# A change to a kernel

A Trainium2 kernel in raw Bass. Each change is traced through the code before it is run; then its result is given, and at the end why.

## The inputs

From the reference program:

~~~python
kernel_name = 'mk_seq_preln_d1_jaxref_r8_ae5e54'
~~~

The reference program's inputs, by name, type and shape:

~~~text
L0_attn_x: float32 [4, 512, 128]
L0_attn_Wd_q_w: float32 [128, 64]
L0_attn_Wd_q_b: float32 [64]
L0_attn_Wu_q_w: float32 [64, 128]
L0_attn_Wu_q_b: float32 [128]
L0_attn_Wq_r_w: float32 [64, 128]
L0_attn_Wq_r_b: float32 [128]
L0_attn_Wk_r_w: float32 [128, 128]
L0_attn_Wk_r_b: float32 [128]
L0_attn_Wd_kv_w: float32 [128, 64]
L0_attn_Wd_kv_b: float32 [64]
L0_attn_Wu_k_w: float32 [64, 128]
L0_attn_Wu_k_b: float32 [128]
L0_attn_Wu_v_w: float32 [64, 128]
L0_attn_Wu_v_b: float32 [128]
L0_attn_Wo_w: float32 [128, 128]
L0_attn_Wo_b: float32 [128]
L0_ffn_Wr: float32 [128, 64]
L0_ffn_br: float32 [64]
L0_ffn_Wup: float32 [64, 128, 32]
L0_ffn_bup: float32 [64, 32]
L0_ffn_Wgate: float32 [64, 128, 32]
L0_ffn_bgate: float32 [64, 32]
L0_ffn_Wdown: float32 [64, 32, 128]
L0_ffn_bdown: float32 [64, 128]
~~~

## The kernel

This version passes the check below. Parts that the changes do not touch are left out, as marked.

~~~python
from contextlib import ExitStack
import concourse.bass as bass
from concourse import mybir
F32 = mybir.dt.float32
BF16 = mybir.dt.bfloat16
I32 = mybir.dt.int32
ALU = mybir.AluOpType
ACT = mybir.ActivationFunctionType
AX = mybir.AxisListType.X
P = 128
B, S, D = 4, 512, 128
NT = S // P
H, HD = 16, 8
LAT = 64
E, HE = 64, 32
GRP, TOPK = 64, 16
TOK = B * S
BUDGET = TOK // GRP * TOPK
HALF = TOK // 2
NB = HALF // GRP
RUN = S // 2
NE = E * HE // P
EPT = P // HE
SCALE = 1.0 / float(H + LAT + LAT) ** 0.5
EPS = 1e-5
QROWS = 48
MROWS = 2
KST = QROWS + MROWS
NPRE, NPOST = 9, 7
NQ = 4
UQ = 2 * NT
NQUAD = B * NQ
ST_LAG = 28
PV_LAG = 5
PT = 8
SORT = [(m, d) for m in (2 ** k for k in range(1, 11)) for d in [0] + [m >> j for j in range(2, 11) if m >> j]]
STAGES_RUN = sum(m <= 256 for m, _ in SORT)
STAGES_PAIR = sum(m <= 512 for m, _ in SORT)
SLOTS = 16 * NQUAD + ST_LAG + 2 * PV_LAG + 2
EARLY = 3 * NE
EARLY_FIRST, EARLY_DIGIT, EARLY_COUNT = 30, 1, 2
DIRECT = 5
DIGITS = 8
WD, WKR, WKRS, WR, WO = 0, 128, 256, 384, 448
WUQ, WQR, WQRS = 0, 128, 256
WUK, WUV = 0, 128
CBD, CCQ, CAQ, CBQ, CCK, CAK, CBK, CUP, CGT = 0, 1, 2, 3, 4, 5, 6, 7, 23
KID, KCOS, KSIN = 0, 128, 640
KTRI, KBLK, KH01, KPAIR, KOTHER, KNEXT, KONE = 0, 128, 256, 384, 512, 640, 768
KEND = 896
def pre_base(b):
    return b * NPRE + max(b - 2, 0) * NPOST
def post_base(b):
    return min(b + 3, B) * NPRE + b * NPOST
def pre_slot(b, k):
    return 64 * (b - 1) + 8 + 3 * k if b else k - NPRE
POST_AT = [34, 37, 40, 43, 51, 54, 61]
def post_slot(b, k):
    return 64 * (b + 1) + POST_AT[k]
def nat_use(n):
    return n + max(0, (n + 12) // 16 - 1)
def mt_use(g):
    return min(16 * (g + 1) + 4, 16 * NQUAD) + g
def build(nc, x, wa, wb, cols, rows, wup, wgate, wdown, bdown, trig, cst, selc, kdig, out):
    ctx = ExitStack()
    with ctx:
        def sb(name, shape, dt=F32):
            return ctx.enter_context(nc.sbuf_tensor(name, shape, dt))
        def sem(name):
            return ctx.enter_context(nc.semaphore(name))
        parts_dram = nc.dram_tensor("parts_dram", (B, 2, 2, 3 * 8, 8 * S), BF16, kind="Internal").ap()
# ... lines 72 to 84 left out
        ident = trig_s[:, KID:KID + P]
        identb = sb("identb", [P, P], BF16)
        cosT, sinT = trig_s[:, KCOS:KCOS + S], trig_s[:, KSIN:KSIN + S]
        xin = sb("xin", [P, B, NT, P])
# ... lines 89 to 99 left out
        qst = sb("qst", [P, 2, 8, S], BF16)
        kst = sb("kst", [P, 2, 8, S], BF16)
        vaug = sb("vaug", [P, 2, NT, H, 32])
        mx = sb("mx", [P, 2, NT, 4])
# ... lines 104 to 117 left out
        other = pt_f[:, 0:HALF]
        kst_f = kst[:, :, :, :].rearrange("p a h t -> p (a h t)")
        fsp = kst_f[:, 0:3 * HALF].rearrange("p (c t) -> p c t", c=3)
        msf = kst_f[0:E, 3 * HALF:3 * HALF + 2 * TOK].bitcast(F32)
# ... lines 122 to 132 left out
        one = sb("one", [P, 16])
# ... lines 134 to 141 left out
        def tiles(flat, first, count):
            return [flat[:, S * k:S * k + S] for k in range(first, first + count)]
# ... lines 144 to 153 left out
        bank = [ctx.enter_context(nc.psum_tensor(f"bank{i}", [P, 512], F32)) for i in range(2)]
        stp = ctx.enter_context(nc.psum_tensor("stp", [P, 2, 2, S], F32))
        obank = ctx.enter_context(nc.psum_tensor("obank", [P, S], F32))
        misc = ctx.enter_context(nc.psum_tensor("misc", [P, 512], F32))
# ... lines 158 to 162 left out
        misc_filled = sem("misc_filled")
        misc_free = sem("misc_free")
        xn_ready = sem("xn_ready")
        var_ready = sem("var_ready")
# ... lines 167 to 205 left out
        def pre_bank(b, k):
            if b:
                return misc[:, :]
            return (misc[:, :], bank[0][:, :], bank[1][:, :], stp[:, 0, 0], stp[:, 0, 1], stp[:, 1, 0],
                    stp[:, 1, 1], obank[:, :], misc[:, :])[k]
        block = ctx.enter_context(nc.Block())
        def h2(q, g1):
            return 4 * (q // 2) + 2 * g1 + q % 2
        @block.sync
        def _(sp):
# ... lines 216 to 225 left out
            def stack(b):
                for a in range(2):
# ... lines 228 to 232 left out
                    if b < 2:
                        sp.wait_ge(vzero, 1)
                    if b >= 2 and a == 0:
                        sp.wait_ge(st_filled, 32 * (b - 1))
                    for hp in range(2):
                        for r0, reps in ((0, 3), (24, 2), (40, 1)):
# ... lines 239 to 243 left out
                            else:
                                part = 3 - reps
                                src = parts_dram[b, 1, hp, 8 * part:8 * part + 8]
                                sp.dma_start(kst[r:r + 8 * reps, b % 2],
                                             src.unsqueeze(0).broadcast_to([reps, 8, 8 * S]))\
                                  .then_inc(stacks_ready[b % 2], 16)
            def mrows(g):
                b, q = divmod(g, NQ)
                sp.wait_ge(nat_free, mt_use(g) + 1)
                for p in range(MROWS):
                    for hp in range(2):
                        a = h2(q, 0)
                        r, m = 64 * hp + QROWS + p, 4 * p + 2 * hp
                        sp.dma_start(qst[r:r + 1, b % 2, a:a + 3:2, :], mts[m:m + 2, g % 2, :])\
                          .then_inc(mrows_ready[g % 2], 16)
            stack(0)
            for b in range(B):
                for q in range(NQ):
                    if q == 2 and b + 1 < B:
                        stack(b + 1)
                    mrows(NQ * b + q)
# ... lines 265 to 287 left out
        def _(pool):
            steps = [0]
            def link(ins):
                steps[0] += 1
                ins.then_inc(pool_step, 1)
                pool.wait_ge(pool_step, steps[0])
            def rsqrt(k):
                pool.wait_ge(var_ready, k + 1)
                pool.tensor_tensor(rstd[:, :], vare[:, :], half_neg[:, :], ALU.pow).then_inc(rstd_ready, 1)
            link(pool.memset(half_neg[:, :], -0.5))
            rsqrt(0)
            pool.wait_ge(loaded_w, 96)
            pool.tensor_copy(identb[:, :], ident).then_inc(consts_ready, 1)
            pool.memset(vaug[:, :, :, :, :], 0.0).then_inc(pool_step, 1)
            steps[0] += 1
            pool.memset(kst[:, :, :, :], 1.0).then_inc(vzero, 1)
            pool.wait_ge(pool_step, steps[0])
            v = vaug[:, :, :, :, :].rearrange("p a k (f j) c -> p (a k f) j c", j=2)
            for j in range(2):
                pool.memset(v[:, :, j, 16 * j + 8:16 * j + 9], 1.0).then_inc(vzero, 1)
            def split(b):
                for a in range(2):
                    pool.wait_ge(misc_free, pre_base(b) + 5 + 3 * a)
                    link(pool.tensor_tensor(rope[:, a, 2], rope[:, a, 2], rope[:, a, 1], ALU.add))
                    pool.wait_ge(parts_stored[b - 1], 64)
                    link(pool.tensor_copy(parts[:, a, 0], rope[:, a, 2]))
                    link(pool.tensor_tensor(rope[:, a, 1], rope[:, a, 2], parts[:, a, 0], ALU.subtract))
                    link(pool.tensor_copy(parts[:, a, 1], rope[:, a, 1]))
                    pool.tensor_tensor(parts[:, a, 2], rope[:, a, 1], parts[:, a, 1], ALU.subtract)\
                        .then_inc(parts_ready, 1)
            def residual(b):
                pool.wait_ge(loaded_x[b], 16)
                if b:
                    pool.wait_ge(misc_free, post_base(b - 1) + 4)
                pool.tensor_tensor(xbo[:, :, :], xin[:, b],
                                   rows_s[:, 128:256].unsqueeze(1).broadcast_to([P, NT, P]), ALU.add)\
                    .then_inc(xbo_ready, 1)
            k = 1
# ... lines 326 to 339 left out
            pool.tensor_copy(sel_s[:, :], selc_s[0:96, :]).then_inc(consts_ready, 1)
            pool.wait_ge(pv_done, NT * NQUAD)
            pool.wait_ge(parts_stored[B - 1], 64)
            pool.wait_ge(misc_free, post_base(B - 1) + NPOST)
            for t in range(EARLY):
                pool.wait_ge(silu_done, t + 1)
                pool.wait_ge(gate_out, t + 1)
                pool.tensor_tensor(early_u[t], act_s[:, t % 2], u_s[:, t % 2], ALU.mult).then_inc(early_done, 1)
        @block.scalar
        def _(act):
            def pre_task(b, k):
                base = pre_base(b) + k + 1
                if k == 0:
                    act.wait_ge(misc_filled, base)
                    if b:
                        act.wait_ge(misc_free, base - 1)
                    nc.scalar.activation(xnT[:, :].rearrange("d (p i) -> d i p", i=NT),
                                         pre_bank(b, k).rearrange("d (i p) -> d i p", i=NT), ACT.Copy)\
                        .then_inc(misc_free, 1)
                if k == 1:
                    act.wait_ge(misc_filled, base)
                    nc.scalar.activation(ctT[:, :], pre_bank(b, k), ACT.Identity, bias=cols_s[:, CBD:CBD + 1])\
                        .then_inc(misc_free, 1)
            def post_task(b, k):
                base = post_base(b) + k + 1
                if k == 2:
                    act.wait_ge(misc_filled, base)
                    nc.scalar.activation(otT[:, :, :], misc[:, :], ACT.Copy).then_inc(misc_free, 1)
                if k == 4:
                    act.wait_ge(misc_filled, base)
                    nc.scalar.activation(x2T[:, S * b:S * b + S].rearrange("d (p i) -> d i p", i=NT),
                                         misc[:, :].rearrange("d (i p) -> d i p", i=NT), ACT.Copy)\
                        .then_inc(misc_free, 1)
                if k == 6:
                    act.wait_ge(misc_filled, base)
                    nc.scalar.activation(scT[:, RUN * b:RUN * b + RUN], misc[:, 0:RUN], ACT.Copy)\
                        .then_inc(misc_free, 1)
            def router_exp(b):
                act.wait_ge(logits_ready, b + 1)
                nc.scalar.activation(sc[:, :, :], sc[:, :, :], ACT.Exp).then_inc(rexp_ready, 1)
            def ffn_out(blk):
                act.wait_ge(down_done, NE * (blk + 1))
                if blk:
                    act.wait_ge(yt_filled, blk)
                nc.scalar.activation(yT, obank[:, :], ACT.Copy).then_inc(yT_ready, 1)
            for dst, src in ((trig_s[:, 0:KCOS], trig[:, 0:KCOS]), (wa_s[:, :], wa), (cols_s[:, :], cols), (wb_s[:, :], wb)):
                act.dma_start(dst, src).then_inc(loaded_w, 16)
            act.wait_ge(loaded_w, 96)
            for k in range(2):
                pre_task(0, k)
            for n in range(SLOTS + 64):
                u = (n - ST_LAG) // 2
                if (n - ST_LAG) % 2 == 0 and 0 <= u < UQ * NQUAD:
                    act.wait_ge(st_filled, u + 1)
                    if u >= PT:
                        act.wait_ge(pv_done, (u - PT) // 2 + 1)
                    nc.scalar.activation(pt[:, u % PT], stp[:, u % 2], ACT.Exp, scale=SCALE)\
                        .then_inc(exp_done, 1)
                if (n - ST_LAG) % 2 == 0 and u % UQ == 2 and (u // UQ) % 2 == 0 and 0 < u // UQ <= NQUAD:
                    g = u // UQ - 1
                    s = (g % NQ) // 2
                    act.wait_ge(pv_done, NT * (g + 1))
                    if g >= NQ:
                        act.wait_ge(misc_filled, post_base(g // NQ - 1) + s + 1)
                    nc.scalar.activation(osb[:, s], obank[:, :], ACT.Copy).then_inc(o_out, 1)
                for b in range(1, B):
                    for k in range(2):
                        if n == pre_slot(b, k):
                            pre_task(b, k)
                for b in range(B):
                    for k in (2, 4, 6):
                        if n == post_slot(b, k):
                            post_task(b, k)
                    if n == post_slot(b, 5) + 2:
                        router_exp(b)
            act.wait_ge(loaded_ffn, 112)
            act.wait_ge(pv_done, NT * NQUAD)
            for t in range(B * NE):
                n = t % NE
                act.wait_ge(up_filled, t + 1)
                if t >= 2:
                    act.wait_ge(early_done, min(t - 1, EARLY))
                if t >= EARLY + 2:
                    act.wait_ge(u_done, t - 1 - EARLY)
                nc.scalar.activation(act_s[:, t % 2], bank[t % 2][:, :], ACT.Silu,
                                     bias=cols_s[:, CUP + n:CUP + n + 1]).then_inc(silu_done, 1)
                if t < EARLY:
                    act.wait_ge(gate_filled, t + 1)
                    nc.scalar.activation(u_s[:, t % 2], stp[:, 0, t % 2], ACT.Identity,
                                         bias=cols_s[:, CGT + n:CGT + n + 1]).then_inc(gate_out, 1)
                if t == EARLY - 1:
                    for blk in range(EARLY // NE - 1):
                        ffn_out(blk)
                if t % NE == 1 and t > EARLY:
                    ffn_out(t // NE - 1)
            ffn_out(B - 1)
        @block.tensor
        def _(pe):
            def tile_w(c):
                return wa_s[:, c:c + P]
            def pre_task(b, k):
                base = pre_base(b) + k
                if b:
                    pe.wait_ge(misc_free, base)
                elif k:
                    pe.wait_ge(misc_free, min(k, 2))
                if k == 0:
                    pe.wait_ge(xn_ready, b + 1)
                    for i in range(NT):
                        last = nc.tensor.transpose(pre_bank(b, k)[:, P * i:P * i + P], xn[:, i], ident)
                elif k == 1:
                    last = nc.tensor.matmul(pre_bank(b, k), tile_w(WD), xnT[:, :], start=True, stop=True)
                elif k in (2, 3, 4):
                    c = (WQR, WQRS, WUQ)[k - 2]
                    last = nc.tensor.matmul(pre_bank(b, k), wb_s[0:64, c:c + P], ctT[0:64, :], start=True, stop=True)
                elif k in (5, 6):
                    last = nc.tensor.matmul(pre_bank(b, k), tile_w((WKR, WKRS)[k - 5]), xnT[:, :], start=True, stop=True)
                elif k == 7:
                    last = nc.tensor.matmul(pre_bank(b, k), wb_s[64:128, WUK:WUK + P], ctT[64:128, :],
                                            start=True, stop=True)
                else:
                    for i in range(NT):
                        last = nc.tensor.matmul(pre_bank(b, k)[:, P * i:P * i + P], ctT[64:128, P * i:P * i + P],
                                                wb_s[64:128, WUV:WUV + P], start=True, stop=True)
                last.then_inc(misc_filled, 1)
            def post_task(b, k):
                pe.wait_ge(misc_free, post_base(b) + k)
                if k in (0, 1):
                    pe.wait_ge(o_out, 2 * b + k + 1)
                    for i in range(NT):
                        last = nc.tensor.transpose(misc[:, P * i:P * i + P], osb[:, k, i::NT], ident)
                elif k == 2:
                    for i in range(NT):
                        last = nc.tensor.transpose(misc[:, P * i:P * i + P], ot[:, i], ident)
                elif k == 3:
                    for i in range(NT):
                        last = nc.tensor.matmul(misc[:, P * i:P * i + P], otT[:, i], tile_w(WO), start=True, stop=True)
                elif k == 4:
                    pe.wait_ge(xn2_ready, b + 1)
                    for i in range(NT):
                        last = nc.tensor.transpose(misc[:, P * i:P * i + P], xn[:, i], ident)
                elif k == 5:
                    for i in range(NT):
                        c = S * b + P * i
                        last = nc.tensor.matmul(misc[:, E * i:E * i + E], x2T[:, c:c + P], wa_s[:, WR:WR + E],
                                                start=True, stop=True)
                else:
                    pe.wait_ge(sc_ready, b + 1)
                    for i in range(NT):
                        r, c = 64 * (i // 2), P * (i % 2)
                        last = nc.tensor.matmul(misc[r:r + 64, c:c + P], sc[:, i], ident, start=True, stop=True)
                last.then_inc(misc_filled, 1)
            def nat(n):
                g, i = divmod(n, 16)
                b, q = divmod(g, NQ)
                t, g1, hp = i // 4, i // 2 % 2, i % 2
                if i == 0 and q == 0:
                    pe.wait_ge(stacks_ready[b % 2], 16 * 12 * (b // 2 + 1))
                use = nat_use(n)
                if use >= 2:
                    pe.wait_ge(nat_free, use - 1)
                r, h = 64 * hp, h2(q, g1)
                nc.tensor.matmul(bank[use % 2][:, :], qst[r:r + QROWS, b % 2, h, P * t:P * t + P],
                                 kst[r:r + QROWS, b % 2, h, :], start=True, stop=True).then_inc(nat_filled, 1)
            def max_rows(g):
                use = mt_use(g)
                pe.wait_ge(nat_free, use - 1)
                pe.wait_ge(mparts_ready, g + 1)
                o = bank[use % 2][0:4 * MROWS, 0:S // 2].bitcast(BF16)
                for t in range(NT):
                    last = nc.tensor.transpose(o[:, P * t:P * t + P],
                                               mpart[:, g % 2, t].rearrange("p a b -> p (a b)"), identb[:, :])
                last.then_inc(nat_filled, 1)
            def scores(u):
                g, k = divmod(u, UQ)
                b, q = divmod(g, NQ)
                kt, g1 = divmod(k, 2)
                if k == 0:
                    pe.wait_ge(mrows_ready[g % 2], 16 * 2 * MROWS * (g // 2 + 1))
                if u >= 2:
                    pe.wait_ge(exp_done, u - 1)
                h = h2(q, g1)
                for hp in range(2):
                    r = 64 * hp
                    last = nc.tensor.matmul(stp[:, u % 2, hp], kst[r:r + KST, b % 2, h, P * kt:P * kt + P],
                                            qst[r:r + KST, b % 2, h, :], start=True, stop=True)
                last.then_inc(st_filled, 1)
            def weigh(v):
                g, kt = divmod(v, NT)
                b, q = divmod(g, NQ)
                j = q % 2
                pe.wait_ge(exp_done, 2 * v + 2)
                if kt == 0:
                    pe.wait_ge(misc_free, pre_base(b) + NPRE)
                if kt == 0 and j == 0 and g:
                    pe.wait_ge(o_out, g // 2)
                for hp in range(2):
                    for g1 in range(2):
                        c = 32 * (2 * hp + g1)
                        last = nc.tensor.matmul(obank[c:c + 32, :], vaug[:, b % 2, kt, 8 * hp + h2(q, g1)],
                                                pt[:, (2 * v + g1) % PT, hp], start=(j == 0 and kt == 0),
                                                stop=(j == 1 and kt == NT - 1), tile_position=(0, c))
                last.then_inc(pv_done, 1)
            pe.wait_ge(loaded_w, 96)
            for k in range(NPRE):
                pre_task(0, k)
            pe.wait_ge(consts_ready, 1)
            pe.wait_ge(vzero, 3)
            for n in range(SLOTS + 64):
                if n < 16 * NQUAD:
                    nat(n)
                if n >= 16 and n % 16 == 3 and n // 16 <= NQUAD:
                    max_rows(n // 16 - 1)
                if (n - ST_LAG) % 2 == 0 and n >= ST_LAG:
                    u = (n - ST_LAG) // 2
                    if u < UQ * NQUAD:
                        scores(u)
                    if u >= PV_LAG and (u - PV_LAG) % 2 == 0 and u - PV_LAG < UQ * NQUAD:
                        weigh((u - PV_LAG) // 2)
                for b in range(1, B):
                    for k in range(NPRE):
                        if n == pre_slot(b, k):
                            pre_task(b, k)
                for b in range(B):
                    for k in range(NPOST):
                        if n == post_slot(b, k):
                            post_task(b, k)
            pe.wait_ge(loaded_ffn, 112)
            def up_gate(t):
                blk, n = divmod(t, NE)
                xb = x2T[:, S * blk:S * blk + S]
                if t >= 2:
                    pe.wait_ge(silu_done, t - 1)
                nc.tensor.matmul(bank[t % 2][:, :], wup_s[:, P * n:P * n + P], xb, start=True, stop=True)\
                    .then_inc(up_filled, 1)
                if t >= 2:
                    pe.wait_ge(gate_out, min(t - 1, EARLY))
                if t >= EARLY + 2:
                    pe.wait_ge(u_done, t - 1 - EARLY)
                nc.tensor.matmul(stp[:, 0, t % 2], wgate_s[:, P * n:P * n + P], xb, start=True, stop=True)\
                    .then_inc(gate_filled, 1)
            for t in range(EARLY_FIRST):
                up_gate(t)
            def summed(k, jobs):
                pe.wait_ge(rmat_in, k + 1)
                for c, w, mat, rhs in jobs:
                    last = nc.tensor.matmul(misc[:, c:c + w], cst_s[:, mat:mat + P], rhs, start=True, stop=True)
                last.then_inc(rmat_out, 1)
            for s in range(DIGITS):
                summed(s, [(0, 16, KONE, cnt[:, :])])
                for k in range(EARLY_DIGIT):
                    up_gate(EARLY_FIRST + s * EARLY_DIGIT + k)
            done = EARLY_FIRST + DIGITS * EARLY_DIGIT
            summed(DIGITS, [(0, 1, KONE, one[:, 0:1]), (1, NB, KTRI, eq[:, :]), (17, NB, KBLK, eq[:, :]),
                            (33, 1, KH01, one[:, 1:2])])
            pe.wait_ge(rmat_in, DIGITS + 2)
            nc.tensor.transpose(misc[0:1, 0:P], one[:, 4:5], ident).then_inc(rmat_out, 1)
            pe.wait_ge(rmat_in, DIGITS + 3)
            nc.tensor.transpose(misc[:, P:P + 1], trow[0:1, P:2 * P], ident[0:1, 0:1]).then_inc(rmat_out, 1)
            for k in range(EARLY_COUNT):
                up_gate(done + k)
            summed(DIGITS + 3, [(0, 2, KPAIR, one[:, 6:8]), (2, B, KOTHER, eqc[:, :]), (2 + B, B, KNEXT, eqc[:, :])])
            for t in range(done + EARLY_COUNT, EARLY):
                up_gate(t)
            pe.wait_ge(fsp_ready, 3)
            for k in range(B * NT):
                b, i = divmod(k, NT)
                for half in range(2):
                    r = 64 * half
                    last = nc.tensor.matmul(misc[r:r + 64, k:k + 1], ping[0][:, RUN * b + i:RUN * b + RUN:NT],
                                            cst_s[:, KBLK + r:KBLK + r + 1], start=True, stop=True)
            last.then_inc(den_done, 1)
            pe.wait_ge(loaded_ffn, 112)
            pe.wait_ge(consts_ready, 2)
            pe.wait_ge(gate_out, EARLY)
            def mask(t):
                blk, n = divmod(t, NE)
                if t >= 2:
                    pe.wait_ge(h_done, t - 1)
                if t == DIRECT:
                    pe.wait_ge(fs_ready, 16 * 14)
                if t < DIRECT:
                    for half in range(2):
                        r = 64 * half
                        for part in range(3):
                            last = nc.tensor.matmul(stp[:, 1 - half, t % 2, 0:RUN], sel_s[r:r + 32, P * n:P * n + P],
                                                    fsp[r:r + 32, part, RUN * blk:RUN * blk + RUN],
                                                    start=part == 0, stop=part == 2)
                else:
                    last = nc.tensor.matmul(stp[:, 1, t % 2], sel_s[:, P * (n % 8):P * (n % 8) + P],
                                            fs[:, n // 8, S * blk:S * blk + S], start=True, stop=True)
                last.then_inc(mask_filled, 1)
            def down(t):
                blk, n = divmod(t, NE)
                pe.wait_ge(h_done, t + 1)
                if n == 0 and blk:
                    pe.wait_ge(yT_ready, blk)
                if n == NE - 1:
                    nc.tensor.matmul(obank[:, :], bdown_s[:, :], msf[:, S * blk:S * blk + S], start=False, stop=False)
                nc.tensor.matmul(obank[:, :], wdown_s[:, n], h_s[:, t % 3], start=n == 0, stop=n == NE - 1)\
                    .then_inc(down_done, 1)
            def back(blk):
                pe.wait_ge(yT_ready, blk + 1)
                pe.wait_ge(y_ready, blk + 0) if blk else pe.wait_ge(den_done, 1)
                for i in range(NT):
                    last = nc.tensor.transpose(misc[:, P * i:P * i + P], vaug_f[:, 7, i::NT], ident)
                last.then_inc(yt_filled, 1)
            for t in range(B * NE):
                blk, n = divmod(t, NE)
                if t >= EARLY:
                    up_gate(t)
                mask(t)
                if t >= 2:
                    down(t - 2)
                if n == 5 and blk:
                    back(blk - 1)
            down(B * NE - 2)
            down(B * NE - 1)
            back(B - 1)
        @block.vector
        def _(dve):
            steps = [0]
            V = nc.vector
            def link(ins):
                steps[0] += 1
                ins.then_inc(dve_step, 1)
                dve.wait_ge(dve_step, steps[0])
            def norm_stats(src):
                for i in range(NT):
                    last = V.bn_stats(stats[:, i], src[:, i])
                link(last)
                for i in range(NT):
                    last = V.bn_aggr(mv[:, i], stats[:, i])
                link(last)
                V.tensor_scalar(vare[:, :], mv[:, :, 1], EPS, None, ALU.add).then_inc(var_ready, 1)
            def norm_apply(src, k):
                dve.wait_ge(rstd_ready, k + 1)
                for i in range(NT):
                    last = V.tensor_scalar(xn[:, i], src[:, i], mv[:, i, 0:1], rstd[:, i:i + 1],
                                           ALU.subtract, ALU.mult)
                return last
            first_norm, second_norm = (0, 1, 2, 4), (3, 5, 6, 7)
            def pre_stats(b):
                dve.wait_ge(loaded_x[b], 16)
                norm_stats(xin[:, b])
            def pre_norm(b):
                norm_apply(xin[:, b], first_norm[b]).then_inc(xn_ready, 1)
            def pre_task(b, k):
                dve.wait_ge(misc_filled, pre_base(b) + k + 1)
                if k in (2, 3, 5, 6):
                    a, c = divmod(k - 2, 3)
                    if b:
                        dve.wait_ge(parts_ready, 2 * (b - 1) + a + 1)
                    col = ((CAQ, CBQ), (CAK, CBK))[a][c]
                    V.scalar_tensor_tensor(out=rope[:, a, c], in0=pre_bank(b, k), scalar=cols_s[:, col:col + 1],
                                           in1=(cosT, sinT)[c], op0=ALU.add, op1=ALU.mult).then_inc(misc_free, 1)
                elif k in (4, 7):
                    a = (k - 4) // 3
                    col = (CCQ, CCK)[a]
                    dve.wait_ge(misc_free, pre_base(b) + k)
                    V.scalar_tensor_tensor(out=rope[:, a, 2], in0=pre_bank(b, k), scalar=cols_s[:, col:col + 1],
                                           in1=rope[:, a, 0], op0=ALU.add, op1=ALU.add).then_inc(misc_free, 1)
                elif k == 8:
                    dve.wait_ge(vzero, 3)
                    if b >= 2:
                        dve.wait_ge(pv_done, NT * NQ * (b - 1))
                    m = pre_bank(b, k).rearrange("p (k f j d) -> p (k f) j d", k=NT, j=2, d=HD)
                    bv = rows_s[:, 0:128].rearrange("p (f j d) -> p f j d", j=2, d=HD)
                    vv = vaug[:, b % 2].rearrange("p k (f j) c -> p k f j c", j=2)
                    mm = pre_bank(b, k).rearrange("p (k f j d) -> p k f j d", k=NT, j=2, d=HD)
                    for j in range(2):
                        last = V.tensor_tensor(vv[:, :, :, j, 16 * j:16 * j + HD], mm[:, :, :, j, :],
                                               bv[:, :, j, :].unsqueeze(1).broadcast_to([P, NT, H // 2, HD]), ALU.add)
                        if j == 0:
                            link(last)
                    last.then_inc(misc_free, 1)
            def split_first(a):
                link(V.tensor_tensor(rope[:, a, 2], rope[:, a, 2], rope[:, a, 1], ALU.add))
                link(V.tensor_copy(parts[:, a, 0], rope[:, a, 2]))
                link(V.tensor_tensor(rope[:, a, 1], rope[:, a, 2], parts[:, a, 0], ALU.subtract))
                link(V.tensor_copy(parts[:, a, 1], rope[:, a, 1]))
                V.tensor_tensor(parts[:, a, 2], rope[:, a, 1], parts[:, a, 1], ALU.subtract).then_inc(parts_ready, 1)
            def post_task(b, k):
                if k in (0, 1, 3, 5):
                    dve.wait_ge(misc_filled, post_base(b) + k + 1)
                if k in (0, 1):
                    m = misc[:, :].rearrange("p (r c) -> p r c", c=16)
                    link(V.reciprocal(rden[:, k], m[:, :, 8]))
                    V.tensor_tensor(ot[:, :, 64 * k:64 * k + 64].rearrange("p i (r d) -> p i r d", d=HD),
                                    misc[:, :].rearrange("p (i r c) -> p i r c", i=NT, c=16)[:, :, :, 0:HD],
                                    rden[:, k].rearrange("p (i r) -> p i r", i=NT)
                                    .unsqueeze(3).broadcast_to([P, NT, 8, HD]), ALU.mult).then_inc(misc_free, 1)
                elif k == 3:
                    dve.wait_ge(xbo_ready, b + 1)
                    V.tensor_tensor(x2[:, b], misc[:, :].rearrange("p (i d) -> p i d", d=P), xbo[:, :, :], ALU.add)\
                        .then_inc(misc_free, 1)
                    dve.wait_ge(misc_free, post_base(b) + k + 1)
                    norm_stats(x2[:, b])
                elif k == 5:
                    V.tensor_tensor(sc[:, :, :], misc[:, 0:NT * E].rearrange("p (i e) -> p i e", e=E),
                                    rows_s[:, 256:320].unsqueeze(1).broadcast_to([P, NT, E]), ALU.add)\
                        .then_inc(misc_free, 1)
                    dve.wait_ge(misc_free, post_base(b) + k + 1)
                    link(V.tensor_reduce(srow[:, 0], sc[:, :, :], AX, ALU.max))
                    V.tensor_tensor(sc[:, :, :], sc[:, :, :], srow[:, 0].unsqueeze(2).broadcast_to([P, NT, E]),
                                    ALU.subtract).then_inc(logits_ready, 1)
            def router_norm(b):
                dve.wait_ge(rexp_ready, b + 1)
                link(V.tensor_reduce(srow[:, 1], sc[:, :, :], AX, ALU.add))
                link(V.reciprocal(srow[:, 2], srow[:, 1]))
                V.tensor_tensor(sc[:, :, :], sc[:, :, :], srow[:, 2].unsqueeze(2).broadcast_to([P, NT, E]),
                                ALU.mult).then_inc(sc_ready, 1)
            def row_max(n):
                g, i = divmod(n, 16)
                t, c = i // 4, 2 * (i % 2) + i // 2 % 2
                use = nat_use(n)
                dve.wait_ge(nat_filled, use + 1)
                V.tensor_reduce(mx[:, g % 2, t, c:c + 1], bank[use % 2][:, :], AX, ALU.max).then_inc(nat_free, 1)
            def max_parts(g):
                dve.wait_ge(nat_free, nat_use(16 * g + 15) + 1)
                if g >= 2:
                    dve.wait_ge(nat_filled, mt_use(g - 2) + 1)
                m = mx[:, g % 2]
                link(V.tensor_scalar(mpart[:, g % 2, :, 0], m, -1.0, None, ALU.mult))
                V.scalar_tensor_tensor(out=mpart[:, g % 2, :, 1], in0=m, scalar=-1.0, in1=mpart[:, g % 2, :, 0],
                                       op0=ALU.mult, op1=ALU.subtract).then_inc(mparts_ready, 1)
            def max_rows(g):
                use = mt_use(g)
                dve.wait_ge(nat_filled, use + 1)
                if g >= 2:
                    dve.wait_ge(mrows_ready[g % 2], 32 * MROWS * (g // 2))
                V.tensor_copy(mts[:, g % 2, :], bank[use % 2][0:4 * MROWS, 0:S // 2].bitcast(BF16))\
                    .then_inc(nat_free, 1)
            def exchange(top_d, low_d, top_s, low_s):
                V.tensor_tensor(top_d, top_s, low_s, ALU.max)
                link(V.tensor_tensor(low_d, top_s, low_s, ALU.min))
# ... lines 776 to 788 left out
            def sort_b(b, ks):
                dve.wait_ge(misc_free, post_base(b) + NPOST)
                for k in ks:
                    sort_stage(k, RUN * b, RUN * b + RUN)
            def merge(b2, ks):
                for k in ks:
                    sort_stage(k, S * (b2 - 1), S * b2)
            pre_stats(0)
            pre_norm(0)
            dve.wait_ge(loaded_w, 96)
            for k in range(2, NPRE):
                pre_task(0, k)
                if k in (4, 7):
                    dve.wait_ge(misc_free, k + 1)
                    split_first(k // 7)
            for n in range(SLOTS + 64):
                if n < 16 * NQUAD:
                    row_max(n)
                if n % 16 == 15 and n // 16 < NQUAD:
                    max_parts(n // 16)
                if n >= 16 and n % 16 == 3 and n // 16 <= NQUAD:
                    max_rows(n // 16 - 1)
                for b in range(B - 1):
# ... lines 812 to 816 left out
                for b in range(1, B):
                    if n == pre_slot(b, 0) - 4:
                        pre_stats(b)
                    if n == pre_slot(b, 0) - 2:
                        pre_norm(b)
                    for k in range(2, NPRE):
                        if n == pre_slot(b, k) + 1:
                            pre_task(b, k)
# ... lines 825 to 854 left out
            def ask():
                asks[0] += 1
                V.engine_nop().then_inc(rmat_in, 1)
                dve.wait_ge(rmat_out, asks[0])
            for s in range(DIGITS):
                link(V.tensor_tensor(cand[:, :], kdig_s[:, s], prefix[:, :].broadcast_to([P, 16]), ALU.bitwise_or))
                link(V.tensor_tensor(ge[:, :, :], gsum[:, :].unsqueeze(1).broadcast_to([P, 16, NB]),
                                     cand[:, :].bitcast(F32).unsqueeze(2).broadcast_to([P, 16, NB]), ALU.is_ge))
                link(V.tensor_reduce(cnt[:, :], ge[:, :, :], AX, ALU.add))
                ask()
                link(V.scalar_tensor_tensor(out=pick[:, :], in0=misc[:, 0:16], scalar=float(BUDGET),
                                            in1=cand[:, :].bitcast(F32), op0=ALU.is_ge, op1=ALU.mult))
                link(V.tensor_reduce(prefix[:, :].bitcast(F32), pick[:, :], AX, ALU.max))
# ... lines 868 to 870 left out
            ask()
            link(V.tensor_copy(rt[:, 0:34], misc[:, 0:34]))
            V.tensor_scalar(one[:, 2:3], rt[:, 0:1], -1.0, float(BUDGET), ALU.mult, ALU.add)
            link(V.tensor_tensor_scan(gr[:, 0], rt[:, 17:33], rt[:, 17:33], 0.0, ALU.add, ALU.max))
# ... lines 875 to 884 left out
            ask()
            link(V.tensor_copy(trow[:, 0:P], misc[0:1, 0:P]))
            for k in range(2):
                last = V.tensor_tensor(trow[:, P + E * k:P + E * k + E], trow[:, 0:E], trow[:, E:P], ALU.min)
            link(last)
            ask()
            link(V.tensor_copy(one[:, 5:6], misc[:, P:P + 1]))
            V.tensor_scalar(ping[0][:, :], scT[:, :], one[:, 5:6], None, ALU.is_gt, ALU.add, accum_out=one[:, 6:7])
            link(V.tensor_scalar(ping[1][:, :], scT[:, :], one[:, 5:6], None, ALU.is_equal))
            link(V.tensor_reduce(eqc[:, :], ping[1][:, :].rearrange("p (b t) -> p b t", b=B), AX, ALU.add))
            ask()
            link(V.tensor_copy(rt[:, 0:2 + 2 * B], misc[:, 0:2 + 2 * B]))
            link(V.scalar_tensor_tensor(out=one[:, 9:10], in0=rt[:, 1:2], scalar=float(GRP), in1=rt[:, 0:1],
                                        op0=ALU.mult, op1=ALU.subtract))
# ... lines 899 to 901 left out
            o_ = other[:, :].rearrange("p (b t) -> p b t", b=B)
            link(V.tensor_tensor(o_, o_, eqo[:, 1].unsqueeze(2).broadcast_to([P, B, RUN]), ALU.add))
            link(V.scalar_tensor_tensor(out=other[:, :], in0=other[:, :], scalar=one[:, 9:10], in1=ping[1][:, :],
                                        op0=ALU.is_le, op1=ALU.mult))
# ... lines 906 to 913 left out
            dve.wait_ge(den_done, 1)
            link(V.tensor_scalar(rtok[:, :], misc[:, 0:NT * B], 1e-6, None, ALU.add))
            link(V.reciprocal(rtok[:, :], rtok[:, :]))
            def finish(blk):
                dve.wait_ge(yt_filled, blk + 1)
                if blk >= 2:
                    dve.wait_ge(stored[blk % 2], 16 * (blk // 2))
                for i in range(NT):
                    k = NT * blk + i
                    last = V.scalar_tensor_tensor(out=y_s[:, blk % 2, i], in0=misc[:, P * i:P * i + P],
                                                  scalar=rtok[:, k:k + 1], in1=x2[:, blk, i],
                                                  op0=ALU.mult, op1=ALU.add)
                last.then_inc(y_ready, 1)
            for t in range(B * NE):
# ... lines 928 to 949 left out
                else:
                    V.tensor_tensor(h_s[:, t % 3], stp[:, 1, t % 2], u, ALU.mult).then_inc(h_done, 1)
                if n == 6 and blk:
                    finish(blk - 1)
            finish(B - 1)
    return nc
def kernel(**inputs):
# ... lines 957 to 977 left out
    one = np.float32(1)
# ... lines 979 to 985 left out
    same = half[:, None] == half[None, :]
# ... lines 987 to 991 left out
        np.ones((P, P))], axis=1).astype(np.float32)
# ... lines 993 to 997 left out
    kdig = np.array([[k << (4 * (DIGITS - 1 - s)) for k in range(8 if s == 0 else 16)] + [0] * (8 if s == 0 else 0)
                     for s in range(DIGITS)], np.int32)
    kdig = np.broadcast_to(kdig.reshape(1, -1), (P, DIGITS * 16))
    arrays = dict(x=f["L0_attn_x"], wa=wa, wb=wb, cols=cols, rows=rows, wup=wup, wgate=wgate, wdown=wdown,
                  bdown=m["bdown"], trig=trig, cst=cst, selc=selc, kdig=kdig)
    arrays = {k: np.ascontiguousarray(v) for k, v in arrays.items()}
    nc = bacc.Bacc("TRN2", target_bir_lowering=False, num_devices=1)
    args = [nc.dram_tensor(k, v.shape, mybir.dt.from_np(v.dtype), kind="ExternalInput").ap() for k, v in arrays.items()]
    out = nc.dram_tensor("out", (B, S, D), F32, kind="ExternalOutput").ap()
# ... lines 1007 to 1010 left out
~~~

## The check

Each version is built for the chip and then run in the instruction-level simulator with its race detector on. The run must end, and the outputs must be finite and agree with the reference within bounds. A version can fail by a data race, a semaphore race, a deadlock, NaN or inf, wrong values, a read of memory that it has not written, or a refusal by the build. The simulator fills memory that was never written with NaN and refuses most reads of bytes that still belong to an earlier tile.

## Change 1, to the kernel above

~~~diff
--- before.py
+++ after.py
@@ -545,7 +545,15 @@
                 pre_task(0, k)
             pe.wait_ge(consts_ready, 1)
             pe.wait_ge(vzero, 3)
+            used = [NPRE, 0]
+            def keep_clock(n):
+                if n - used[1] >= 3 and n < 16 * NQUAD:
+                    pe.wait_ge(misc_free, used[0])
+                    for k in range(1):
+                        nc.tensor.matmul(misc[:, 0:512], identb[:, :], identb[:, :].unsqueeze(1).broadcast_to([P, 512 // P, P]),
+                                         start=True, stop=True)
             for n in range(SLOTS + 64):
+                keep_clock(n)
                 if n < 16 * NQUAD:
                     nat(n)
                 if n >= 16 and n % 16 == 3 and n // 16 <= NQUAD:
@@ -554,16 +562,19 @@
                     u = (n - ST_LAG) // 2
                     if u < UQ * NQUAD:
                         scores(u)
-                    if u >= PV_LAG and (u - PV_LAG) % 2 == 0 and u - PV_LAG < UQ * NQUAD:
+                    if u >= PV_LAG and (u - PV_LAG) % 4 == 0 and u - PV_LAG < UQ * NQUAD:
                         weigh((u - PV_LAG) // 2)
+                        weigh((u - PV_LAG) // 2 + 1)
                 for b in range(1, B):
                     for k in range(NPRE):
                         if n == pre_slot(b, k):
                             pre_task(b, k)
+                            used[:] = used[0] + 1, n
                 for b in range(B):
                     for k in range(NPOST):
                         if n == post_slot(b, k):
                             post_task(b, k)
+                            used[:] = used[0] + 1, n
             pe.wait_ge(loaded_ffn, 112)
             def up_gate(t):
                 blk, n = divmod(t, NE)
~~~

### Trace

1. Diff, hunk by hunk.
 - Hunk 1 adds `used = [NPRE, 0]` and `keep_clock(n)`: a wait on `misc_free`, then one matmul of `identb` by a broadcast of `identb` into `misc[:, 0:512]`. It has no increment and is called at the head of each slot n.
 - Hunk 2 changes `weigh` from every second u to every fourth, two calls at a time. It touches `obank`, `pt`, `vaug`, `pv_done` and `exp_done`.
 - Hunk 2 also updates `used` after each `pre_task` (b ≥ 1) and each `post_task`.

2. Operand legality. `identb` is BF16 [128,128], so both operands match in dtype. The moving view is [128,4,128] with a zero step in the middle, 512 columns in all. The output is 512 fp32, one 2 KiB bank, which is the limit the Trainium skill gives for one matmul (PSUM page). Partitions come from dim 0 in every operand. The output is written as 2-D and the moving operand as 3-D. Element counts agree at 512 per partition, and a matmul streams the moving columns in order, so the shapes describe the same work.

3. Who writes `identb`? Pool does, by `pool.tensor_copy(identb[:, :], ident).then_inc(consts_ready, 1)`. PE runs `pe.wait_ge(consts_ready, 1)` before the loop, and the second increment of that semaphore comes only after `pv_done` reaches 64. The read is covered.

4. Does `used[0]` equal the number of misc tasks issued? The constants give pre0 (9), pre1, pre2, post0, pre3, post1, post2, post3.
 - Slots: pre1 is 8..32, pre2 72..96, post0 98..125, pre3 136..160, post1 162..189, post2 226..253, post3 290..317. The order agrees with `pre_base` = 0, 9, 18, 34 and `post_base` = 27, 43, 50, 57.
 - So after pre(1,0), `used[0]` is 10, and at n=101 it is 28 = `post_base(0)+1`.
 - The wait is therefore for every task issued so far. Each task gives exactly one `misc_free`, so no subset of increments can meet it. For batch 0 the nine increments come from two engines, but 9 needs all of them.

5. Can a dummy matmul overwrite data still being read? The increment sits on the last reader of each task.
 - Post k 0/1 reads misc in `reciprocal`, closed by `link`, then in the `tensor_tensor` that increments. Pre k=8 has two reads, the first linked, the second incrementing.
 - Pre k 2..7, and post 3 and 5, are one VectorE read each; ScalarE tasks are one activation each.
 - Pool does not touch `misc`. Thus the bank is idle at `misc_free >= used[0]`, and that wait orders the write after the reads.

6. Can a dummy matmul run into the next task? The next task is written by PE. The Trainium skill states that matmuls start and complete in program order (TensorE page), so the task's writes land after the dummy's. The reader waits on `misc_filled` from the task's last instruction, which finishes after the dummy. Both use `start=True` or a transpose that overwrites; no open accumulation lives in misc. Where a task fills fewer columns (post 5: 256, post 6: 256), its readers take only those.

7. Does the early wait stall PE on something PE has yet to issue? First trip: n=3, `used` = [9,0]. VectorE finishes batch 0's `pre_task` calls before its slot loop; k=8 needs `vzero` 3, from Pool alone. `split_first` needs no later PE work. Clear.
 - Pre trip: pre(1,2) at slot 14, dummy at n=17. VectorE handles it at slot 15, after `row_max(15)` and `max_parts(0)`; `nat(15)` and `nat(16)` are already issued. Clear.
 - ScalarE handles k 0/1 and post 2/4/6 at the slot of the task itself, where the `exp` needs scores that PE issued in that slot.

8. Longer chains. Pre(2,2) on VectorE waits `parts_ready` 3, from Pool `split(1)`, which needs `misc_free` 14 and `parts_stored[0]`, far earlier. Pre(3,2) needs 5, from `split(2)`, hanging on stack 1, whose place in the sync queue follows `mrows(1)`, slot 35. Neither looks ahead of slot 139.
 - Pre(b,8) waits `pv_done` 16 or 32: `weigh(15)` now issues at slot 94, before slot 96; `weigh(31)` at 158, before 160. Clear.

9. Post tasks on VectorE. Their slots lie in lines left out, so they cannot be read. If the work is done at post_slot+1 or +2, `nat` of that slot is issued before the dummy at +3; only +3 or later would close a cycle. The printed spacing of 3 between post 0 and post 1, and `router_exp` on ScalarE at post_slot(5)+2, suit an early slot: the logits must be ready there. The printed lines show no cycle. Last trips: post(2,5) at 246, dummies at 249..253; post(2,6) at 253, and n=256 is excluded. Post 3 comes at 290, after all dummies.

10. Paired `weigh`. u=5 gives v=0,1; u=9 gives 2,3; u=129 gives 62,63, at slot 286 of 360. All 64 are issued once, in order.
 - `weigh(v+1)` waits `exp_done` 2v+4. `scores(2v+5)`, just before it, already waits `exp_done` ≥ 2v+4. So the wait adds nothing.

11. Can ScalarE starve meanwhile? Between pairs, PE issues `scores` up to 2v+9, the last needing exp 2v+7, which waits `pv_done` ≥ (2v-1)//2+1 = v. PE has already issued weighs 0..v+1. No cycle. Slot reuse in `pt` stays guarded by that same wait.

12. Does pairing break `obank`? Odd v is never kt=0, so `start` and `wait_ge(o_out, g // 2)` stay on the even call at its old slot.
 - The copy for g=1 waits `pv_done` 8: weighs 6,7 issue at u=17, the copy is at u=18, and weigh(8) at u=21 waits `o_out` 1. Last: g=15 at u=130, weighs 62,63 at u=129. Bank reads and writes stay apart.
 - Can moving odd weighs earlier read `vaug` too soon? The batch's first weigh, even, waits `misc_free` `pre_base(b)+NPRE`, and the odd ones follow it on the queue.

13. Weighing. No fault follows from the printed lines. The riskiest new access is the dummy write to `misc`, closed by `pe.wait_ge(misc_free, used[0])`; its values are never consumed. The residual risk is a hidden late VectorE slot for post tasks (a hang), or an objection to the 3-D moving view. The forecast is a pass.

Verdict before the run: it passes the check (chance of passing: 87 in 100).

### Result

The version passed the check.

## Why change 1 passed

A near version failed with a data race:

~~~text
PsumBankConflict: PSUM bank conflict (core 0): PE WRITE(misc) and the earlier PE WRITE(misc) both use PSUM bank 7, partitions 0-31, and nothing orders them: the earlier instruction is PE instruction #73 and engine PE is only synchronized with PE instructions through #69. PSUM collision: two Tensor Engine matmuls from different row tiles (stationary operands at SBUF partitions 0 and 64, tiling mode 64x128) write the same PSUM bank quadrant (partitions 0-127 and 0-127) without ordering. The PE array runs different row tiles of one tiling mode concurrently; on trn2 this is NRT error 1004 (PSUM_COLLISION) at 4 or more fp32 columns per matmul and silently wrong sums at 1-2 columns.
[cut]
~~~

From that version to this one:

~~~diff
--- before.py
+++ after.py
@@ -551,5 +551,5 @@
                     pe.wait_ge(misc_free, used[0])
                     for k in range(1):
-                        nc.tensor.matmul(misc[:, 0:512], kst[0:KST, 0, 0, 0:P], kst[0:KST, 0, 0, 0:512],
+                        nc.tensor.matmul(misc[:, 0:512], identb[:, :], identb[:, :].unsqueeze(1).broadcast_to([P, 512 // P, P]),
                                          start=True, stop=True)
             for n in range(SLOTS + 64):
~~~

The easiest place to break is a dummy matmul followed by the next `misc` task on PE. The dummy has no increment, so `pe.wait_ge(misc_free, base)` in the task does not cover it. What keeps it safe is its operand: `identb[:, :]` spans all 128 partitions, so it occupies every row group and cannot run beside a task in another row tile.

The near version used `kst[0:KST, 0, 0, 0:P]`. `KST` is 50 rows from partition 0, hence the message's 64x128 mode. `pre_task(1, 7)` at slot 29 uses `wb_s[64:128, ...]`, the other row tile, and writes the same bank.

The likely pair is the slot-29 dummy and that task. Counting matmuls and transposes from 1, that dummy is #73. `nat(29)` waits `nat_free` 29, which covers `nat(27)`, #69, as in the message.

The deciding rule stands in the message and in the Trainium skill's PSUM page: different row tiles of one tiling mode must not write one bank quadrant unordered. The TensorE page's in-order completion does not lift it. Without dummies, each batch b ≥ 1 task's `misc_free` wait covers the previous `misc` write. No chip run is shown.

The trace in hindsight. Step 6 decided the case on too little: "matmuls start and complete in program order" does not cover different row tiles. The missing reason is the dummy's 128 rows.

Step 3: "the second increment of that semaphore comes only after `pv_done` reaches 64". It is printed before `pool.wait_ge(pv_done, NT * NQUAD)`; it still follows the `identb` copy on Pool.

Step 10: "`scores(2v+5)`, just before it, already waits". For v=62 that is scores(129), never issued since 129 ≥ 128; scores(127) waits 126, so weigh(63)'s wait for 128 does add something, harmlessly.

Step 9 guessed left-out VectorE slots, and step 8's `parts_stored` timing rested on left-out lines. The pass settles both for the simulator, and the 3-D moving view for this build.

To carry over. When a filler matmul without an increment is put before other TensorE writes to the same PSUM bank, compare the stationary operands' start partitions and row counts: queue order does not suffice across row tiles of one tiling mode that write the same bank quadrant, while a 128-row operand leaves no separate row tile to run beside it.
